# A change to a kernel

A Trainium2 kernel in raw Bass. Each change is traced through the code before it is run; then its result is given, and at the end why.

## The inputs

From the reference program:

~~~python
kernel_name = 'mk_flamingo_gated_d1_seqx_r8_0f966a'
~~~

The reference program's inputs, by name, type and shape:

~~~text
x: float32 [8, 256, 128]
ctx_1024: float32 [8, 64, 128]
g_xattn: float32 [1]
g_ffn: float32 [1]
L0_xattn_Wq: float32 [128, 128]
L0_xattn_Wkv: float32 [128, 256]
L0_xattn_Wout: float32 [128, 128]
L0_xattn_bout: float32 [128]
L0_ffn_Wg: float32 [128, 8]
L0_ffn_bg: float32 [8]
L0_ffn_W1: float32 [8, 128, 512]
L0_ffn_W2: float32 [8, 128, 512]
L0_ffn_W3: float32 [8, 512, 128]
~~~

## The kernel

This version passes the check below. Parts that the changes do not touch are left out, as marked.

~~~python
import concourse.bass as bass
from concourse import mybir
from contextlib import ExitStack
def flamingo_gated_block(nc, x, ctx, g_xattn, g_ffn, wq, wk, wv, wout, bout, wg, bg, w1, w2, w3,
                         slots_dram, answers_dram, out):
    fp32, bf16 = mybir.dt.float32, mybir.dt.bfloat16
    i32, u32 = mybir.dt.int32, mybir.dt.uint32
    ALU = mybir.AluOpType
    ACT = mybir.ActivationFunctionType
    AX = mybir.AxisListType
    B, N, D = x.shape
    M = ctx.shape[1]
    HEADS, HD = 16, 8
    PAIRS = HEADS // 2
    UP = 4
    UNITS = 2 * B
    KEYS = M + N
    T = B * N
    TILES = T // 128
    GROUPS = ((0, 1), (1, 1), (2, 2), (4, 2), (6, 2))
    GROUP_OF = [g for g, (_, n) in enumerate(GROUPS) for _ in range(n)]
    STORES = B // 2
    E, _, H = w1.shape
# ... lines 24 to 35 left out
    VB = 18
    VBLKS = 3 * PAIRS * 2
    VW = 32
    C_ID, C_IDX, C_W, C_MEAN, C_RSTD = D, D + 1, D + 3, D + 5, D + 7
    ROW = D + 8
# ... lines 41 to 45 left out
    with es:
        def sb(name, shape, dt=fp32):
            return es.enter_context(nc.sbuf_tensor(name, shape, dt))
        def sem(name):
            return es.enter_context(nc.semaphore(name))
        PS = es.enter_context(nc.psum_tensor("PS", [128, 8, 512], fp32))
        xs = sb("xs", [128, TILES, ROW])
        kst = sb("kst", [128, B * PAIRS * KEYS], bf16)
        qst = sb("qst", [128, B * PAIRS * N], bf16)
        pt = sb("pt", [128, 2, 2 * UP, 512])
        vp = sb("vp", [128, B * VBLKS * VB + VW])
        kp = sb("kp", [128, 3, B, KEYS], bf16)
        qp = sb("qp", [128, 3, B, N], bf16)
# ... lines 59 to 65 stand in the diff
        mean = sb("mean", [128, 128])
        bg2 = sb("bg2", [128, 2, E])
        gx = sb("gx", [128, 1])
        gf = sb("gf", [128, 1])
        tgx = sb("tgx", [128, 1])
        tgf = sb("tgf", [128, 1])
        ident = sb("ident", [128, 128])
# ... lines 73 to 83 left out
        veps = sb("veps", [128, TILES])
        rstd = sb("rstd", [128, TILES])
        veps2 = sb("veps2", [128, 2, 2])
        mx = sb("mx", [128, 2, 2, 2 * UP])
        mxb = sb("mxb", [128, 2, 2, 2, 2, UP], bf16)
        mrow = sb("mrow", [128, 2, N], bf16)
# ... lines 90 to 95 stand in the diff
        lab = sb("lab", [128, 2, 2, E], bf16)
        run = sb("run", [128, 2, E], bf16)
        run1 = sb("run1", [128, E], bf16)
# ... lines 99 to 106 left out
        pace = sb("pace", [128, 4])
        wt = sb("wt", [128, 2, 3, ST_TILES])
        ptf = pt[:, 1, :, :].rearrange("p b c -> p (b c)")
        hcat = ptf[:, 0:B * KEYS].rearrange("p (b k) -> p b k", k=KEYS)
        o = B * KEYS
        xn = [ptf[:, o + 2 * D * i:o + 2 * D * i + 2 * D].rearrange("p (t d) -> p t d", d=D) for i in range(2)]
        o += 4 * D
        ctxs = ptf[:, o:o + 4 * D].rearrange("p (t d) -> p t d", d=D)
        rq = [work[:, N * i:N * i + N] for i in range(3)]
        rk = [work[:, 3 * N + KEYS * i:3 * N + KEYS * i + KEYS] for i in range(3)]
# ... lines 117 to 123 stand in the diff
        def keys_of(r, g):
            b0, n = GROUPS[g]
            return kst[r, b0 * PAIRS * KEYS:(b0 + n) * PAIRS * KEYS].rearrange("p (g b k) -> p g b k", g=PAIRS, b=n)
# ... lines 127 to 159 left out
        small_in = sem("small_in")
        zeros_set = sem("zeros_set")
        vp_zeroed = sem("vp_zeroed")
        vp_set = sem("vp_set")
        fixed_set = sem("fixed_set")
        consts = sem("consts")
        cast = sem("cast")
        bias_scaled = sem("bias_scaled")
# ... lines 168 to 171 left out
        rstd_ready = sem("rstd_ready")
# ... lines 173 to 179 left out
        v_ready = sem("v_ready")
# ... lines 181 to 188 left out
        v_done = sem("v_done")
        stack_in = [sem(f"stack_in{g}") for g in range(len(GROUPS))]
# ... lines 191 to 200 left out
        ot_done = sem("ot_done")
        oT_ready = sem("oT_ready")
        rec_done = sem("rec_done")
        att_done = sem("att_done")
        attT_ready = sem("attT_ready")
        attT_done = sem("attT_done")
        y_ready = sem("y_ready")
        x1_done = sem("x1_done")
# ... lines 209 to 217 stand in the diff
        e01_done = sem("e01_done")
        pos_ready = sem("pos_ready")
        wts_done = sem("wts_done")
        dest_ready = sem("dest_ready")
        halfway = sem("halfway")
# ... lines 223 to 225 left out
        ex_in = [sem(f"ex_in{e}") for e in range(E)]
# ... lines 227 to 235 left out
        added = sem("added")
        stored = sem("stored")
# ... lines 238 to 244 stand in the diff
        AT_MAX = -2 * SL + 2
        AT_SPLIT = -SL
        AT_MT = -SL + 3
        AT_MROW = -SL + 4
# ... lines 249 to 255 left out
        AT_NORM = 2 * SL + 4
        AT_ATTT = 2 * SL + 6
        AT_ATTC = 2 * SL + 8
        AT_PROJ = 2 * SL + 10
# ... lines 260 to 279 stand in the diff
        def batch_due(tick, slot, at, late_at=None):
            U = due(tick, slot, at)
            if U in EVERY and U % 2 and (late_at is None or U // 2 < LATE):
                return U // 2
            if late_at is not None:
                U = due(tick, slot, late_at)
                if U in EVERY and U % 2 and U // 2 >= LATE:
                    return U // 2
# ... lines 288 to 297 stand in the diff
            bank = (7, 0, 1)[s] if e == E - 1 else 6 + e % 2
            return PS[0:n, bank, 128 * s:128 * s + D]
        def positions_at(b):
            return POS_LATE if b >= LATE else POS
# ... lines 302 to 336 left out
        def _(sp):
            def load_tokens(g):
                b0, n = GROUPS[g]
                sp.dma_start(xs[:, 2 * b0:2 * (b0 + n), 0:D], x_tiles(x)[:, 2 * b0:2 * (b0 + n), :]).then_inc(x_in[g], 16)
            load_tokens(0)
# ... lines 342 to 353 stand in the diff
            load_parts(sp, load_k, KPART, 0, (0,))
            load_parts(sp, load_q, QPART, 0, (1,))
            load_parts(sp, load_k, KPART, 0, (1,))
            load_parts(sp, load_q, QPART, 0, (2,))
# ... lines 358 to 361 left out
            def load_maxima(U):
                gp, i, g0 = place(U)
                sp.wait_ge(mrow_done, U + 1)
                sp.dma_start(queries_of(slice(FIXED, 128, 4 * RPD), gp)[:, g0:g0 + UP, i, :],
                             mrow[0:4 * UP, U % 2, :]).then_inc(m_in[U % 2], 16)
            def load_expert(e):
                if e >= 2:
                    sp.wait_ge(h_ready, HC * (e - 1))
                sp.dma_start(w1s[:, e % 2, :], w1[e]).then_inc(wx_in[e % 2], 16)
                sp.dma_start(w2s[:, e % 2, :], w2[e]).then_inc(wx_in[e % 2], 16)
                if e >= 2:
                    sp.wait_ge(yo_ready, ST_TILES * (e - 1))
                sp.dma_start(w3s[:, e % 2, :, :], w3[e].rearrange("(c p) d -> p c d", p=128)
                             ).then_inc(w3_in[e % 2], 16)
            def store_tokens(g):
                sp.wait_ge(x1_done, 2 * g + 2)
                sp.dma_start(x_tiles(out)[:, 4 * g:4 * g + 4, :], xs[:, 4 * g:4 * g + 4, 0:D]).then_inc(stored, 16)
# ... lines 379 to 399 left out
            for i in range(2):
                sp.wait_ge(sent[i], 16 * 4 * B // 2)
            sp.wait_ge(st_ready, UP * UNITS)
# ... lines 403 to 411 left out
            sp.wait_ge(stored, 16 * STORES)
            sp.wait_ge(added, 16 * ST_TILES * E)
        @block.gpsimd
        def _(pool):
            nc.gpsimd.memset(ident[:, :], 0.0).then_inc(consts, 1)
            pool.wait_ge(consts, 1)
# ... lines 418 to 423 stand in the diff
                b0, n = GROUPS[g]
                t0, t1 = 2 * b0, 2 * (b0 + n)
                pool.wait_ge(stat, 2 * t1)
                nc.gpsimd.tensor_scalar(veps[:, t0:t1], mv[:, t0:t1, 1], 1.0, EPS, ALU.mult, ALU.add
                                        ).then_inc(eps_added, 1)
                pool.wait_ge(eps_added, g + 1)
                nc.gpsimd.tensor_tensor(rstd[:, t0:t1], veps[:, t0:t1], half[:, 0:t1 - t0], ALU.pow
                                        ).then_inc(rstd_ready, 1)
            def third_parts(b):
                pool.wait_ge(q2_done, b + 1)
                nc.gpsimd.tensor_tensor(qp[:, 2, b, :], rq[b % 3], qp[:, 1, b, :], ALU.subtract).then_inc(q3_done, 1)
                pool.wait_ge(k2_done, b + 1)
                nc.gpsimd.tensor_tensor(kp[:, 2, b, :], rk[b % 3], kp[:, 1, b, :], ALU.subtract).then_inc(k3_done, 1)
            rstd_of(0)
            nc.gpsimd.memset(maskb[:, :], 0.0).then_inc(consts, 1)
            nc.gpsimd.memset(ones[:, :], 1.0).then_inc(consts, 1)
            nc.gpsimd.memset(halves[:, :, :], 0.0).then_inc(consts, 1)
            nc.gpsimd.memset(blank[:, :, :], 0.0).then_inc(consts, 1)
            rstd_of(1)
            pool.wait_ge(consts, 7)
            for i, p0 in enumerate((0, 64)):
                if i:
                    pool.wait_ge(consts, 9)
                mv_, hv = maskb[p0:p0 + 64, :], halves[p0:p0 + 64, :, :]
                nc.gpsimd.affine_select(out=mv_, in_=mv_, compare_op=ALU.is_ge, fill=MASKED, base=0,
                                        pattern=[[-1, 128]], channel_multiplier=1).then_inc(consts, 1)
                nc.gpsimd.affine_select(out=hv, in_=hv, compare_op=ALU.not_equal, fill=1.0, base=0,
                                        pattern=[[64, 2], [-1, 128]], channel_multiplier=1).then_inc(consts, 1)
            pool.wait_ge(consts, 11)
# ... lines 453 to 458 left out
            pool.wait_ge(vp_set, 4)
            rstd_of(2)
# ... lines 461 to 466 stand in the diff
                                    pattern=[[1, 128]], channel_multiplier=-1).then_inc(consts, 1)
            nc.gpsimd.iota(iotak[:, :, :], pattern=[[0, 4], [1, E]], base=0, channel_multiplier=0,
# ... lines 469 to 478 stand in the diff
                if b == 0:
                    pool.wait_ge(bias_scaled, 1)
                    pool.wait_ge(xn_ready, B)
                bv = bb[:, :]
# ... lines 483 to 486 left out
            def clear_slots(n):
                if n == 0:
                    pool.wait_ge(consts, N_CONSTS)
                nc.gpsimd.dma_start(slots.rearrange("(p n) c -> p n c", p=128)[:, CLEAR * n:CLEAR * n + CLEAR, :],
                                    blank[:, :, :]).then_inc(dram_zero, 16)
            def select(U, i):
                pool.wait_ge(exp_done, UP * U + UP // 2 * (i + 1))
                v = pt[:, U % 2, UP * i:UP * i + UP, :]
                last = v[:, :, 0:128].rearrange("p h (c q) -> p h c q", c=2)
                nc.gpsimd.affine_select(out=last, in_=last, compare_op=ALU.is_ge, fill=0.0, base=64,
                                        pattern=[[0, UP], [0, 2], [1, 64]], channel_multiplier=-1).then_inc(sel_done, 1)
                mid = v[:, :, 320:448]
                nc.gpsimd.affine_select(out=mid, in_=mid, compare_op=ALU.is_ge, fill=0.0, base=0,
                                        pattern=[[0, UP], [1, 128]], channel_multiplier=-1).then_inc(sel_done, 1)
            def norm_batch(b):
# ... lines 502 to 504 left out
                pool.wait_ge(eps_added, len(GROUPS) + b + 1)
                nc.gpsimd.tensor_tensor(beside(b, C_RSTD, 1)[:, :, 0], veps2[:, b % 2, :], half[:, 0:2], ALU.pow
                                        ).then_inc(rstd_ready, 1)
            def send_rows(b, n):
                k, t = n // 2, n % 2
                if n == 0:
                    if b == 0:
                        pool.wait_ge(dram_zero, 16 * (SLOTS // 128 // CLEAR))
                    pool.wait_ge(dest_ready, b + 1)
                    pool.wait_ge(rstd_ready, len(GROUPS) + b + 1)
                nc.gpsimd.indirect_dma_start(
                    out=slots, out_offset=bass.IndirectOffsetOnAxis(
                        ap=dest[:, b % 2, 2 * t + k:2 * t + k + 1], axis=0),
                    in_=xs[:, 2 * b + t, :], in_offset=None,
                    bounds_check=SLOTS - 1, oob_is_err=False).then_inc(sent[b % 2], 16)
            for tick in range(-1, UNITS + 7):
                for slot in range(SL):
# ... lines 522 to 526 left out
                        if (U := due(tick, slot, AT_SEL[i])) in EVERY:
                            select(U, i)
# ... lines 529 to 540 stand in the diff
                    pool.wait_ge(stored, 16 * STORES)
                else:
                    pool.wait_ge(added, 16 * ST_TILES * e)
                for s in range(ST_TILES):
                    pool.wait_ge(yr_done, ST_TILES * e + s + 1)
                    n = 128 if s < ST_TILES - 1 else LAST
                    nc.gpsimd.indirect_dma_start(
# ... lines 548 to 550 left out
                        bounds_check=T - 1, oob_is_err=False, compute_op=ALU.add).then_inc(added, 16)
        @block.scalar
        def _(act):
# ... lines 554 to 556 left out
            act.dma_start(xs[:, 4:8, 0:D], x_tiles(x)[:, 4:8, :]).then_inc(x_in[2], 16)
# ... lines 558 to 565 left out
            nc.scalar.copy(hcat[:, :, 0:M], PS[:, 7, :].rearrange("p (b m) -> p b m", m=M)).then_inc(ctxT_done, 1)
            def tokens_turned(b):
                act.wait_ge(tr_ready, b + 1)
                nc.scalar.copy(hcat[:, b, M:KEYS], PS[:, b % 2, 0:N]).then_inc(hT_ready, 1)
            tokens_turned(0)
            tokens_turned(1)
            for b in range(B):
                act.wait_ge(q_ready, b + 1)
                nc.scalar.copy(qp[:, 0, b, :], PS[:, 2 + b % 2, 0:N]).then_inc(q1_done, 1)
                act.wait_ge(k_ready, b + 1)
                nc.scalar.copy(kp[:, 0, b, :], PS[:, 4 + b % 2, 0:KEYS]).then_inc(k1_done, 1)
                act.wait_ge(rq_done, b + 1)
                nc.scalar.copy(qp[:, 1, b, :], rq[b % 3]).then_inc(q2_done, 1)
                act.wait_ge(v_ready, b + 1)
# ... lines 580 to 582 left out
                nc.scalar.copy(vplaces(0, 128, b, 0, 2), v[:, 0:256].rearrange("p (g q d) -> p g q d", q=2, d=HD))
                nc.scalar.copy(vplaces(64, 128, b, 2, 1),
                               PS[64:128, 6 + b % 2, 256:384].rearrange("p (g q d) -> p g q d", q=2, d=HD)
# ... lines 586 to 592 stand in the diff
                act.wait_ge(mT_ready, U + 1)
                if U >= 2:
                    act.wait_ge(m_in[U % 2], 16 * (U // 2))
                nc.scalar.copy(mrow[0:4 * UP, U % 2, :], MT[0:4 * UP, :]).then_inc(mrow_done, 1)
            def exponentials(U, p):
                if p == 0 and U >= 2:
                    act.wait_ge(pv_done, U - 1)
                act.wait_ge(st_ready, UP * U + p + 1)
                nc.scalar.activation(pt[:, U % 2, 2 * p:2 * p + 2, :], PS[:, 4:6, :], ACT.Exp, scale=SCALE
                                     ).then_inc(exp_done, 1)
            def values_out(V):
                act.wait_ge(pv_done, V + 1)
                if V == 0:
                    act.wait_ge(q3_done, B)
# ... lines 607 to 621 stand in the diff
                        if (U := due(tick, slot, AT_EXP + 4 * p)) in EVERY:
# ... lines 623 to 634 stand in the diff
                        if b == B - 1:
                            nc.scalar.activation(gate[:, 0, 0:1], tgf[:, :], ACT.Silu)
            def tokens_in(e):
# ... lines 638 to 640 left out
                nc.scalar.copy(xT[:, e % 2, :], PS[:, e % 2, 0:CAP]).then_inc(xT_done, 1)
            tokens_in(0)
            for e in range(E):
                for c in range(HC):
# ... lines 645 to 650 left out
                    nc.scalar.activation(gate[:, n % 2, :], PS[:, 2 + n % 2, 0:CAP], ACT.Silu).then_inc(gate_done, 1)
        @block.vector
        def _(dve):
            nc.vector.memset(zeros[:, :], 0.0).then_inc(zeros_set, 1)
            nc.vector.memset(vp[:, 0:B // 2 * VBLKS * VB], 0.0).then_inc(vp_zeroed, 1)
# ... lines 656 to 666 left out
            def norm_tokens(b):
                dve.wait_ge(rstd_ready, GROUP_OF[b] + 1)
# ... lines 669 to 689 left out
            stats_of(0)
            stats_of(1)
# ... lines 692 to 697 stand in the diff
            for b in range(B):
                parts(b)
                if b + 3 < B:
                    norm_tokens(b + 3)
# ... lines 702 to 707 stand in the diff
                a = 2 * (n % 2)
                nc.vector.tensor_reduce(mx[:, U % 2, 0, 2 * p:2 * p + 2], PS[:, a:a + 2, 0:192], axis=AX.X, op=ALU.max)
                nc.vector.tensor_reduce(mx[:, U % 2, 1, 2 * p:2 * p + 2], PS[:, a:a + 2, 192:512], axis=AX.X,
                                        op=ALU.max).then_inc(max_done, 1)
            def split_maxima(U, step):
                m = mx[:, U % 2, :, :].rearrange("p t (g q) -> p t q g", q=2)
                if step == 0:
                    dve.wait_ge(max_done, UP * (U + 1))
# ... lines 716 to 718 left out
                if step == 1:
                    dve.wait_ge(split_done, 2 * U + 1)
                    nc.vector.tensor_tensor(mxb[:, U % 2, :, :, 1, :], m, mxb[:, U % 2, :, :, 0, :], ALU.subtract
# ... lines 722 to 728 stand in the diff
                if b >= 2 and V % 2 == 0:
                    dve.wait_ge(attT_ready, b - 1)
                for t in range(2):
# ... lines 732 to 738 stand in the diff
            def tokens_norm(b, step):
                base = S_STAT + 4 * b
                if step == 0:
                    dve.wait_ge(y_ready, b + 1)
                    if b == 0:
# ... lines 744 to 751 stand in the diff
                        nc.vector.bn_stats(stats[:, i, :], xs[:, 2 * b + i, 0:D]).then_inc(stat, 1)
                if step == 2:
                    for i in range(2):
                        dve.wait_ge(stat, base + i + 1)
                        nc.vector.bn_aggr(xs[:, 2 * b + i, C_MEAN:C_MEAN + 2], stats[:, i, :]).then_inc(stat, 1)
# ... lines 757 to 766 stand in the diff
                if step == 1:
                    dve.wait_ge(route, r + 1)
                    for t in range(2):
                        c = nc.vector.max(top[:, t, :], lg[:, t, :])
                    c.then_inc(route, 1)
                if step == 2:
                    dve.wait_ge(route, r + 2)
                    for t in range(2):
                        c = nc.vector.max_index(topi[:, t, :], top[:, t, :], lg[:, t, :])
                    c.then_inc(route, 1)
                    nc.vector.tensor_tensor(d01[:, :], top[:, :, 1], top[:, :, 0], ALU.subtract).then_inc(d01_ready, 1)
                if step == 3:
                    dve.wait_ge(route, r + 3)
                    nc.vector.tensor_copy(beside(b, C_IDX, TOPK), topi[:, :, 0:TOPK]).then_inc(route, 1)
                if step == 4:
                    if b == 0:
                        dve.wait_ge(consts, N_CONSTS)
                    dve.wait_ge(route, r + 4)
                    iv = beside(b, C_IDX, TOPK)
                    nc.vector.tensor_tensor(oh[:, :, :].rearrange("p (t k) e -> p t k e", k=TOPK),
# ... lines 787 to 789 left out
                                            ALU.is_equal).then_inc(route, 1)
                if step == 5:
                    dve.wait_ge(route, r + 5)
# ... lines 793 to 807 left out
            def destinations(b, step):
                wr = S_WTS * b
                if step == 0:
                    dve.wait_ge(e01_done, b + 1)
                    nc.vector.tensor_scalar(s01[:, :], e01[:, :], 1.0, None, ALU.add).then_inc(wts_done, 1)
                if step == 1:
                    dve.wait_ge(wts_done, wr + 1)
                    nc.vector.reciprocal(beside(b, C_W, 1)[:, :, 0], s01[:, :]).then_inc(wts_done, 1)
                    dve.wait_ge(pos_ready, b + 1)
                    pv = positions_at(b)
                    nc.vector.tensor_tensor(ohp[:, :, :].rearrange("p (t k) e -> p t k e", k=TOPK),
# ... lines 819 to 821 left out
                                            ALU.mult).then_inc(wts_done, 1)
                if step == 2:
                    dve.wait_ge(wts_done, wr + 3)
                    nc.vector.tensor_tensor(beside(b, C_W + 1, 1)[:, :, 0], beside(b, C_W, 1)[:, :, 0], e01[:, :], ALU.mult)
                    nc.vector.tensor_reduce(posk[:, :], ohp[:, :, :], axis=AX.X, op=ALU.add).then_inc(wts_done, 1)
                if step == 3:
                    dve.wait_ge(wts_done, wr + 4)
                    nc.vector.tensor_scalar(over[:, :], posk[:, :], float(CAP), float(NEVER), ALU.is_gt, ALU.mult)
                    nc.vector.scalar_tensor_tensor(slotf[:, :].rearrange("p (t k) -> p t k", k=TOPK),
                                                   beside(b, C_IDX, TOPK), float(CAP),
                                                   posk[:, :].rearrange("p (t k) -> p t k", k=TOPK), ALU.mult, ALU.add
                                                   ).then_inc(wts_done, 1)
                if step == 4:
                    dve.wait_ge(wts_done, wr + 5)
                    if b >= 2:
                        dve.wait_ge(sent[b % 2], 16 * 4 * (b // 2))
                    nc.vector.scalar_tensor_tensor(dest[:, b % 2, :], slotf[:, :], -1.0, over[:, :], ALU.add, ALU.add
                                                   ).then_inc(dest_ready, 1)
# ... lines 840 to 847 stand in the diff
                    for p in range(UP):
                        if (U := due(tick, slot, AT_MAX + 4 * p)) in EVERY:
# ... lines 850 to 865 left out
            def gated(e, c):
                n = HC * e + c
                dve.wait_ge(gate_done, n + 1)
                nc.vector.tensor_tensor(hid[:, e % 2, c, :], PS[:, 4 + n % 2, 0:CAP], gate[:, n % 2, :],
                                        ALU.mult).then_inc(hid_done, 1)
# ... lines 871 to 917 left out
        def _(pe):
            def transpose(src, n, bank):
                for i in range(n):
                    c = nc.tensor.transpose(PS[:, bank, 128 * i:128 * i + 128], src[:, i, :], ident[:, :])
                return c
# ... lines 923 to 927 left out
            pe.wait_ge(consts, 2)
            pe.wait_ge(ctx_in, 16)
# ... lines 930 to 935 stand in the diff
                pe.wait_ge(hT_ready, b + 1)
                if b >= 2:
                    pe.wait_ge(rq_done, b - 1)
                nc.tensor.matmul(PS[:, 2 + b % 2, 0:N], wqs[:, :], hcat[:, b, M:KEYS], start=True, stop=True
                                 ).then_inc(q_ready, 1)
                if b >= 2:
# ... lines 942 to 952 stand in the diff
            def keep_active(bank, n):
                ov = ones[:, :]
# ... lines 955 to 990 left out
                c.then_inc(s_ready, 1)
            def scores_t(U, p):
# ... lines 993 to 999 stand in the diff
                    pe.wait_ge(exp_done, n)
                for k0, (c0, c1, q0) in zip((0, 128, 192), PT_COLS):
# ... lines 1002 to 1006 left out
            def values(V, step):
                b, g0 = V // 2, UP * (V % 2)
                if step == 0:
                    pe.wait_ge(sel_done, 4 * (V + 1))
                    if V >= 1:
                        pe.wait_ge(ot_done, V)
                    pe.wait_ge(mrow_done, min(V + 3, UNITS))
                chunk = step // 2
                c0, c1, q0 = PT_COLS[chunk]
# ... lines 1016 to 1022 left out
            def maxima_t(U):
                pe.wait_ge(split_done, 2 * (U + 1))
                if U == 0:
                    pe.wait_ge(v_done, B)
                if U >= 1:
                    pe.wait_ge(mrow_done, U)
                if U >= 3:
                    pe.wait_ge(ot_done, U - 2)
# ... lines 1031 to 1036 left out
            def turn_values(V):
                pe.wait_ge(ot_done, V + 1)
                if V >= 1:
# ... lines 1040 to 1052 stand in the diff
                for t in range(2):
                    c = nc.tensor.transpose(MISC[:, 128 * t:128 * t + 128], att[:, b % 2, t, :], ident[:, :])
# ... lines 1055 to 1085 stand in the diff
                    pe.wait_ge(max_done, UP * UNITS)
                pos = positions_at(b)
                cur, rn = lab[:, b % 2, :, :], run[:, b % 2, :]
# ... lines 1089 to 1092 left out
                nc.tensor.matmul(pos[:, 1, :], ones[:, :], rn, start=False, stop=True).then_inc(pos_ready, 1)
            pe.wait_ge(consts, 11)
# ... lines 1095 to 1109 stand in the diff
                        if (U := due(tick, slot, AT_S1 + 4 * p)) in EVERY:
                            scores(U, p)
# ... lines 1112 to 1117 stand in the diff
                            pe.wait_ge(max_done, UP * UNITS)
                        keep_active(1, 2)
# ... lines 1120 to 1124 left out
                    if (V := due(tick, slot, AT_OT)) in EVERY:
                        turn_values(V)
                    if (b := batch_due(tick, slot, AT_ATTT)) in BATCHES:
# ... lines 1128 to 1137 stand in the diff
            for n in range(4):
                pe.wait_ge(halfway, n + 1)
# ... lines 1140 to 1221 left out
~~~

## The check

Each version is built for the chip and then run in the instruction-level simulator with its race detector on. The run must end, and the outputs must be finite and agree with the reference within bounds. A version can fail by a data race, a semaphore race, a deadlock, NaN or inf, wrong values, a read of memory that it has not written, or a refusal by the build. The simulator fills memory that was never written with NaN and refuses most reads of bytes that still belong to an earlier tile.

## Change 1, to the kernel above

~~~diff
--- before.py
+++ after.py
@@ -59,7 +59,7 @@
         wqs = sb("wqs", [128, D])
         wks = sb("wks", [128, D])
         wvs = sb("wvs", [128, D])
-        wos = sb("wos", [128, D])
+        wos = sb("wos", [128, D + E])
         bb = sb("bb", [128, D])
         wgs = sb("wgs", [128, E])
         wgc = sb("wgc", [128, E])
@@ -90,6 +90,9 @@
         work = sb("work", [128, 3 * (N + KEYS)])
         rec = sb("rec", [128, 2, UP, 2])
         lg = sb("lg", [128, 2, E])
+        lg0 = sb("lg0", [128, 2, E])
+        xg = sb("xg", [128, TILES, E])
+        std = sb("std", [128, TILES])
         top = sb("top", [128, 2, 8])
         topi = sb("topi", [128, 2, 8], u32)
         oh = sb("oh", [128, 4, E])
@@ -117,7 +120,7 @@
         att = work[:, 0:4 * D].rearrange("p (a t d) -> p a t d", a=2, t=2)
         ots = work[:, 2 * N:4 * N].rearrange("p (a n) -> p a n", a=2)
         attT = work[:, 4 * N:5 * N]
-        h2t = work[:, 5 * N:6 * N]
+        wT = ptf[:, B * KEYS + 4 * D:B * KEYS + 6 * D]
         slots = bass.AP(tensor=answers_dram.tensor, offset=answers_dram.offset, ap=[[ROW, SLOTS], [1, ROW]])
         def beside(b, c, n):
             return xs[:, 2 * b:2 * b + 2, c:c + n]
@@ -209,9 +212,14 @@
         tanh_done = sem("tanh_done")
         wg_mean = sem("wg_mean")
         wgc_done = sem("wgc_done")
-        h2T_ready = sem("h2T_ready")
-        h2T_done = sem("h2T_done")
-        lg_ready = sem("lg_ready")
+        mean_set = sem("mean_set")
+        wg_in = sem("wg_in")
+        std_ready = sem("std_ready")
+        xg_done = sem("xg_done")
+        wT_ready = sem("wT_ready")
+        wT_done = sem("wT_done")
+        wgp_ready = sem("wgp_ready")
+        wgp_done = sem("wgp_done")
         route = sem("route")
         lab_ready = sem("lab_ready")
         d01_ready = sem("d01_ready")
@@ -238,7 +246,7 @@
         S_ROUTE = 7
         S_WTS = 5
         S_STAT = 2 * TILES
-        N_CONSTS = 16
+        N_CONSTS = 15
         EVERY, BATCHES = range(UNITS), range(B)
         SL = 16
         AT_S1 = -2 * SL
@@ -260,20 +268,17 @@
         AT_X1 = 2 * SL + 12
         AT_STAT = (2 * SL + 13, 2 * SL + 15)
         AT_RSTD = 2 * SL + 15
-        AT_H2T = 3 * SL + 6
-        AT_H2C = 3 * SL + 8
-        AT_LG = 3 * SL + 10
-        AT_TOP = (3 * SL + 12, 3 * SL + 13, 3 * SL + 15, 4 * SL, 4 * SL + 1, 4 * SL + 3, 4 * SL + 5, 4 * SL + 6)
-        AT_E01 = 4 * SL + 4
-        AT_POS = 4 * SL + 13
-        AT_DEST = (4 * SL + 8, 4 * SL + 15, 5 * SL, 5 * SL + 1, 5 * SL + 2)
-        AT_SENT = (5 * SL + 8, 5 * SL + 10, 5 * SL + 16, 5 * SL + 18)
+        AT_TOP = (3 * SL + 2, 3 * SL + 3, 3 * SL + 5, 3 * SL + 6, 3 * SL + 7, 3 * SL + 9, 3 * SL + 11, 3 * SL + 12)
+        AT_E01 = 3 * SL + 6
+        AT_POS = 3 * SL + 10
+        AT_DEST = (3 * SL + 8, 3 * SL + 13, 3 * SL + 14, 3 * SL + 15, 4 * SL)
+        AT_SENT = (4 * SL + 8, 4 * SL + 10, 4 * SL + 16, 4 * SL + 18)
         LATE = B - 2
-        LATE_TOP = tuple(3 * SL + 12 + i // 2 for i in range(8))
-        LATE_E01 = 3 * SL + 14
-        LATE_POS = 3 * SL + 15
-        LATE_DEST = (3 * SL + 15, 4 * SL, 4 * SL + 1, 4 * SL + 1, 4 * SL + 2)
-        LATE_SENT = ((4 * SL + 3, 4 * SL + 4, 4 * SL + 20, 4 * SL + 21), (4 * SL + 3, 4 * SL + 4, 4 * SL + 5, 4 * SL + 6))
+        LATE_TOP = tuple(3 * SL + i // 2 for i in range(8))
+        LATE_E01 = 3 * SL + 2
+        LATE_POS = 3 * SL + 3
+        LATE_DEST = (3 * SL + 3, 3 * SL + 4, 3 * SL + 5, 3 * SL + 5, 3 * SL + 6)
+        LATE_SENT = tuple(3 * SL + 7 + i for i in range(4))
         def due(tick, slot, at):
             n = SL * tick + slot - at
             return n // SL if n % SL == 0 else None
@@ -288,10 +293,14 @@
             return None
         O = PS[:, 6, 0:N]
         MT = PS[:, 6, N:2 * N]
-        OT = PS[:, 7, 0:N].rearrange("p (t j c) -> p t j c", t=2, j=UP)
         MISC = PS[:, 7, N:2 * N]
-        LOGITS = PS[:, 7, 0:2 * E].rearrange("p (t e) -> p t e", e=E)
-        POS = PS[:, 7, 2 * E:4 * E].rearrange("p (t e) -> p t e", e=E)
+        PROJ0 = 2 * N - 2 * (D + E)
+        PROJ = PS[:, 7, PROJ0:2 * N].rearrange("p (t c) -> p t c", t=2)
+        POS = PS[:, 7, 0:2 * E].rearrange("p (t e) -> p t e", e=E)
+        OROWS = VW * (UP - 1) + VB
+        def turned(t, c, dims):
+            v = PS[:, 7, OROWS * t + c:OROWS * t + c + 1]
+            return bass.AP(tensor=v.tensor, offset=v.offset, ap=[v.ap[0], *dims])
         POS_LATE = PS[:, 0, 0:2 * E].rearrange("p (t e) -> p t e", e=E)
         PT_COLS = ((64, 320, 0), (320, 512, 64), (0, 64, 192))
         def answers(e, s, n):
@@ -342,12 +351,13 @@
             for w, s in ((wq, wqs), (wk, wks)):
                 sp.dma_start(s[:, :], w).then_inc(w_in, 16)
             load_tokens(1)
+            sp.dma_start(wgs[:, :], wg).then_inc(wg_in, 16)
             load_tokens(3)
             load_tokens(4)
-            for s, w in ((gx, g_xattn.partition_broadcast(128)), (gf, g_ffn.partition_broadcast(128)), (wgs, wg),
+            for s, w in ((gx[:, :], g_xattn.partition_broadcast(128)), (gf[:, :], g_ffn.partition_broadcast(128)),
                          (bg2[:, 0, :], bg.partition_broadcast(128)), (bg2[:, 1, :], bg.partition_broadcast(128)),
-                         (wos, wout), (bb, bout.partition_broadcast(128))):
-                sp.dma_start(s[:, :], w).then_inc(small_in, 16)
+                         (wos[:, 0:D], wout), (bb[:, :], bout.partition_broadcast(128))):
+                sp.dma_start(s, w).then_inc(small_in, 16)
             sp.wait_ge(fixed_set, 2)
             sp.wait_ge(zeros_set, 1)
             load_parts(sp, load_q, QPART, 0, (0,))
@@ -418,6 +428,7 @@
             nc.gpsimd.affine_select(out=ident[:, :], in_=ident[:, :], compare_op=ALU.not_equal, fill=1.0, base=0,
                                     pattern=[[-1, 128]], channel_multiplier=1).then_inc(consts, 1)
             nc.gpsimd.memset(half[:, :], -0.5).then_inc(consts, 1)
+            nc.gpsimd.memset(mean[:, :], 1.0 / D).then_inc(mean_set, 1)
             nc.gpsimd.memset(qst[:, 0:PAIRS * N].bitcast(fp32), 0.0).then_inc(fixed_set, 1)
             nc.gpsimd.memset(kst[:, 0:PAIRS * KEYS], -1.0).then_inc(fixed_set, 1)
             def rstd_of(g):
@@ -461,6 +472,8 @@
             third_parts(0)
             rstd_of(3)
             rstd_of(4)
+            pool.wait_ge(rstd_ready, len(GROUPS))
+            nc.gpsimd.tensor_tensor(std[:, :], veps[:, :], rstd[:, :], ALU.mult).then_inc(std_ready, 1)
             for b in range(1, B):
                 third_parts(b)
             nc.gpsimd.affine_select(out=tri[:, :], in_=ones[:, :], compare_op=ALU.is_ge, fill=0.0, base=0,
@@ -469,10 +482,9 @@
                            allow_small_or_imprecise_dtypes=True).then_inc(consts, 1)
             nc.gpsimd.iota(xs[:, :, C_ID:C_ID + 1].bitcast(i32), pattern=[[128, TILES], [0, 1]], base=0,
                            channel_multiplier=1).then_inc(consts, 1)
-            nc.gpsimd.memset(mean[:, :], 1.0 / D).then_inc(consts, 1)
             nc.gpsimd.iota(blank[:, :, D:D + 1].bitcast(i32), pattern=[[0, CLEAR], [0, 1]], base=NEVER,
                            channel_multiplier=0).then_inc(consts, 1)
-            pool.wait_ge(small_in, 16 * 7)
+            pool.wait_ge(small_in, 16 * 6)
             pool.wait_ge(tanh_done, 1)
             nc.gpsimd.tensor_scalar(bb[:, :], bb[:, :], tgx[:, 0:1], None, ALU.mult).then_inc(bias_scaled, 1)
             def add_bias(b):
@@ -529,12 +541,10 @@
                     if (b := batch_due(tick, slot, AT_RSTD)) in BATCHES:
                         norm_batch(b)
                     for n in range(4):
-                        for late in LATE_SENT:
-                            b = batch_due(tick, slot, AT_SENT[n], late[n])
-                            if b in BATCHES and LATE_SENT[max(b - LATE, 0)] is late:
-                                send_rows(b, n)
-                                if b == B - 1:
-                                    nc.gpsimd.memset(pace[:, n:n + 1], 0.0).then_inc(halfway, 1)
+                        if (b := batch_due(tick, slot, AT_SENT[n], LATE_SENT[n])) in BATCHES:
+                            send_rows(b, n)
+                            if b == B - 1:
+                                nc.gpsimd.memset(pace[:, n:n + 1], 0.0).then_inc(halfway, 1)
             tokens = out.rearrange("b n d -> (b n) d")
             for e in range(E):
                 if e == 0:
@@ -586,7 +596,7 @@
                                ).then_inc(v_done, 1)
                 if b + 2 < B:
                     tokens_turned(b + 2)
-            act.wait_ge(small_in, 16 * 7)
+            act.wait_ge(small_in, 16 * 6)
             nc.scalar.activation(tgx[:, :], gx[:, :], ACT.Tanh)
             nc.scalar.activation(tgf[:, :], gf[:, :], ACT.Tanh).then_inc(tanh_done, 1)
             def maxima_row(U):
@@ -607,15 +617,12 @@
                     act.wait_ge(k3_done, B)
                 if V >= 2:
                     act.wait_ge(oT_ready, V - 1)
-                nc.scalar.copy(ots[:, V % 2, :], O).then_inc(ot_done, 1)
+                nc.scalar.copy(ots[0:OROWS, V % 2, :], PS[0:OROWS, 6, 0:N]).then_inc(ot_done, 1)
             def attention_out(b):
                 act.wait_ge(attT_ready, b + 1)
                 if b >= 1:
                     act.wait_ge(y_ready, b)
                 nc.scalar.copy(attT, MISC).then_inc(attT_done, 1)
-            def tokens_turned_again(b):
-                act.wait_ge(h2T_ready, b + 1)
-                nc.scalar.copy(h2t, MISC).then_inc(h2T_done, 1)
             for tick in range(-1, UNITS + 7):
                 for slot in range(SL):
                     for p in range(UP):
@@ -623,12 +630,13 @@
                             exponentials(U, p)
                     if (U := due(tick, slot, AT_MROW)) in EVERY:
                         maxima_row(U)
+                    if tick == -1 and slot == 11:
+                        act.wait_ge(wT_ready, 1)
+                        nc.scalar.copy(wT, PS[:, 5, 0:2 * D]).then_inc(wT_done, 1)
                     if (U := due(tick, slot, AT_OTS)) in EVERY:
                         values_out(U)
                     if (b := batch_due(tick, slot, AT_ATTC)) in BATCHES:
                         attention_out(b)
-                    if (b := batch_due(tick, slot, AT_H2C)) in BATCHES:
-                        tokens_turned_again(b)
                     if (b := batch_due(tick, slot, AT_E01, LATE_E01)) in BATCHES:
                         act.wait_ge(d01_ready, b + 1)
                         nc.scalar.activation(e01[:, :], d01[:, :], ACT.Exp).then_inc(e01_done, 1)
@@ -692,6 +700,8 @@
             norm_tokens(0)
             norm_tokens(1)
             stats_of(2)
+            dve.wait_ge(wg_mean, 1)
+            nc.vector.tensor_tensor(wgc[:, :], wgs[:, :], PS[:, 6, 3 * D:3 * D + E], ALU.subtract).then_inc(wgc_done, 1)
             norm_tokens(2)
             nc.vector.tensor_copy(identb[:, :], ident[:, :])
             nc.vector.memset(run[:, 0, :], 0.0).then_inc(cast, 1)
@@ -702,6 +712,12 @@
                 second_part(b)
                 if b < 2:
                     stats_of(3 + b)
+            dve.wait_ge(std_ready, 1)
+            dve.wait_ge(v_done, B)
+            sv = std[:, :]
+            nc.vector.tensor_tensor(xg[:, :, :], PS[:, 7, 3 * D:4 * D].rearrange("p (t e) -> p t e", e=E),
+                                    bass.AP(tensor=sv.tensor, offset=sv.offset, ap=[sv.ap[0], [1, TILES], [0, E]]),
+                                    ALU.mult).then_inc(xg_done, 1)
             def maxima(U, p):
                 n = UP * U + p
                 dve.wait_ge(s_ready, n + 1)
@@ -722,7 +738,7 @@
                                             ).then_inc(split_done, 1)
             def invert(V):
                 dve.wait_ge(oT_ready, V + 1)
-                nc.vector.reciprocal(rec[:, :, :, :], OT[:, :, :, HD:2 * HD + 2:HD + 1]).then_inc(rec_done, 1)
+                nc.vector.reciprocal(rec[:, :, :, :], turned(0, HD, ([OROWS, 2], [VW, UP], [HD + 1, 2]))).then_inc(rec_done, 1)
             def normalize(V):
                 b, g0 = V // 2, UP * (V % 2)
                 dve.wait_ge(rec_done, V + 1)
@@ -732,7 +748,7 @@
                     rv = rec[:, t, :, :]
                     c = nc.vector.tensor_tensor(
                         att[:, b % 2, t, 2 * HD * g0:2 * HD * (g0 + UP)].rearrange("p (j q d) -> p j q d", q=2, d=HD),
-                        OT[:, t, :, 0:2 * HD + 2].rearrange("p j (q d) -> p j q d", q=2)[:, :, :, 0:HD],
+                        turned(t, 0, ([VW, UP], [HD + 1, 2], [1, HD])),
                         bass.AP(tensor=rv.tensor, offset=rv.offset, ap=[rv.ap[0], [2, UP], [1, 2], [0, HD]]),
                         ALU.mult)
                 c.then_inc(att_done, 1)
@@ -744,8 +760,11 @@
                         dve.wait_ge(tanh_done, 1)
                     dve.wait_ge(bias_added, b + 1)
                     v = beside(b, 0, D)
-                    nc.vector.scalar_tensor_tensor(v, MISC.rearrange("p (t d) -> p t d", t=2), tgx[:, 0:1], v,
-                                                   ALU.mult, ALU.add).then_inc(x1_done, 1)
+                    nc.vector.scalar_tensor_tensor(v, PROJ[:, :, 0:D], tgx[:, 0:1], v, ALU.mult, ALU.add)
+                    if b == 0:
+                        dve.wait_ge(wgp_done, 1)
+                    nc.vector.scalar_tensor_tensor(lg0[:, :, :], PROJ[:, :, D:D + E], tgx[:, 0:1],
+                                                   xg[:, 2 * b:2 * b + 2, :], ALU.mult, ALU.add).then_inc(x1_done, 1)
                 if step == 1:
                     dve.wait_ge(x1_done, b + 1)
                     for i in range(2):
@@ -757,10 +776,10 @@
             def top_two(b, step):
                 r = S_ROUTE * b
                 if step == 0:
-                    dve.wait_ge(lg_ready, b + 1)
+                    dve.wait_ge(x1_done, b + 1)
                     dve.wait_ge(rstd_ready, len(GROUPS) + b + 1)
                     for t in range(2):
-                        c = nc.vector.scalar_tensor_tensor(lg[:, t, :], LOGITS[:, t, :],
+                        c = nc.vector.scalar_tensor_tensor(lg[:, t, :], lg0[:, t, :],
                                                            xs[:, 2 * b + t, C_RSTD:C_RSTD + 1], bg2[:, t, :],
                                                            ALU.mult, ALU.add)
                     c.then_inc(route, 1)
@@ -840,8 +859,13 @@
             for tick in range(-2, UNITS + 7):
                 for slot in range(SL):
                     if tick == -1 and slot == 13:
-                        dve.wait_ge(wg_mean, 1)
-                        nc.vector.tensor_tensor(wgc[:, :], wgs[:, :], PS[:, 5, 0:E], ALU.subtract).then_inc(wgc_done, 1)
+                        dve.wait_ge(wgp_ready, 1)
+                        nc.vector.tensor_copy(wos[:, D:D + E], PS[:, 5, 2 * D:2 * D + E])
+                        dve.wait_ge(xg_done, 1)
+                        bv = PS[:, 5, 2 * D + E:2 * D + 2 * E]
+                        nc.vector.tensor_tensor(xg[:, :, :], xg[:, :, :],
+                                                bass.AP(tensor=bv.tensor, offset=bv.offset,
+                                                        ap=[bv.ap[0], [0, TILES], [1, E]]), ALU.add).then_inc(wgp_done, 1)
                     for step in range(2):
                         if (U := due(tick, slot, AT_SPLIT + step)) in EVERY:
                             split_maxima(U, step)
@@ -930,6 +954,9 @@
             transpose(ctxs, 4, 7).then_inc(ctxT_ready, 1)
             turn_tokens_in(0)
             turn_tokens_in(1)
+            pe.wait_ge(mean_set, 1)
+            pe.wait_ge(wg_in, 16)
+            nc.tensor.matmul(PS[:, 6, 3 * D:3 * D + E], mean[:, :], wgs[:, :], start=True, stop=True).then_inc(wg_mean, 1)
             pe.wait_ge(w_in, 48)
             pe.wait_ge(ctxT_done, 1)
             for b in range(B):
@@ -942,11 +969,18 @@
                     pe.wait_ge(rk_done, b - 1)
                 nc.tensor.matmul(PS[:, 4 + b % 2, 0:KEYS], wks[:, :], hcat[:, b, :], start=True, stop=True
                                  ).then_inc(k_ready, 1)
+                if b == 0:
+                    pe.wait_ge(wgc_done, 1)
                 if b >= 2:
                     pe.wait_ge(v_done, b - 1)
                 for i, k0 in enumerate((0, 128, 192)):
                     c = nc.tensor.matmul(PS[:, 6 + b % 2, 128 * i:128 * i + 128], hcat[:, b, k0:k0 + 128], wvs[:, :],
                                          start=True, stop=True)
+                if b % 2:
+                    for i in range(4):
+                        tok = hcat[:, b - 1 + i // 2, M + 128 * (i % 2):M + 128 * (i % 2) + 128]
+                        c0 = 3 * D + 2 * E * (b - 1) + E * i
+                        c = nc.tensor.matmul(PS[:, 7, c0:c0 + E], tok, wgc[:, :], start=True, stop=True)
                 c.then_inc(v_ready, 1)
                 if b + 2 < B:
                     turn_tokens_in(b + 2)
@@ -993,7 +1027,7 @@
                 gp, i, g0 = place(U)
                 if p == 0:
                     if U == 0:
-                        pe.wait_ge(wgc_done, 1)
+                        pe.wait_ge(wgp_done, 1)
                     pe.wait_ge(m_in[U % 2], 16 * (U // 2 + 1))
                 n = UP * U + p
                 if n >= 1:
@@ -1040,13 +1074,11 @@
                     pe.wait_ge(att_done, V)
                 if V % 2 == 0 and V >= 2:
                     pe.wait_ge(x1_done, V // 2)
-                if V % 2 == 0 and V >= 4:
-                    pe.wait_ge(wts_done, S_WTS * (V // 2 - 2) + 3)
-                if V % 2 and V >= 3:
-                    pe.wait_ge(route, S_ROUTE * ((V - 3) // 2) + 1)
+                if V % 2 and V >= 3 and (V - 3) // 2 < LATE:
+                    pe.wait_ge(wts_done, S_WTS * ((V - 3) // 2) + 3)
                 for t in range(2):
-                    c = nc.tensor.transpose(PS[:, 7, 128 * t:128 * t + 128], ots[:, V % 2, 128 * t:128 * t + 128],
-                                            ident[:, :])
+                    c = nc.tensor.transpose(PS[:, 7, OROWS * t:OROWS * t + OROWS],
+                                            ots[0:OROWS, V % 2, 128 * t:128 * t + 128], ident[0:OROWS, 0:OROWS])
                 c.then_inc(oT_ready, 1)
             def turn_attention(b):
                 pe.wait_ge(att_done, 2 * b + 2)
@@ -1055,31 +1087,17 @@
                 c.then_inc(attT_ready, 1)
             def project(b):
                 pe.wait_ge(attT_done, b + 1)
-                if b == 0:
-                    pe.wait_ge(small_in, 16 * 7)
                 for t in range(2):
-                    c = nc.tensor.matmul(MISC[:, 128 * t:128 * t + 128], attT[:, 128 * t:128 * t + 128], wos[:, :],
+                    c = nc.tensor.matmul(PROJ[:, t, :], attT[:, 128 * t:128 * t + 128], wos[:, :],
                                          start=True, stop=True)
                 c.then_inc(y_ready, 1)
-            def turn_tokens(b):
-                pe.wait_ge(x1_done, b + 1)
-                pe.wait_ge(att_done, min(2 * b + 3, UNITS))
-                for t in range(2):
-                    c = nc.tensor.transpose(MISC[:, 128 * t:128 * t + 128], xs[:, 2 * b + t, 0:D], ident[:, :])
-                c.then_inc(h2T_ready, 1)
-            def logits(b):
-                pe.wait_ge(h2T_done, b + 1)
-                for t in range(2):
-                    c = nc.tensor.matmul(LOGITS[:, t, :], h2t[:, 128 * t:128 * t + 128], wgc[:, :],
-                                         start=True, stop=True)
-                c.then_inc(lg_ready, 1)
             def positions(b):
                 if b == 0:
                     pe.wait_ge(consts, N_CONSTS)
                 pe.wait_ge(lab_ready, b + 1)
                 pe.wait_ge(route, S_ROUTE * b)
                 if b < LATE:
-                    pe.wait_ge(x1_done, b + 2)
+                    pe.wait_ge(att_done, 2 * b + 3)
                 elif b > LATE:
                     pe.wait_ge(wts_done, S_WTS * (b - 1) + 3)
                 else:
@@ -1095,15 +1113,24 @@
             pe.wait_ge(cast, 1)
             pe.wait_ge(fixed_set, 2)
             pe.wait_ge(rq_done, B)
-            def gate_means():
-                pe.wait_ge(consts, N_CONSTS)
-                pe.wait_ge(small_in, 16 * 7)
+            def turn_weights():
+                pe.wait_ge(small_in, 16 * 6)
+                pe.wait_ge(bias_scaled, 1)
                 pe.wait_ge(rk_done, B)
-                nc.tensor.matmul(PS[:, 5, 0:E], mean[:, :], wgs[:, :], start=True, stop=True).then_inc(wg_mean, 1)
+                nc.tensor.transpose(PS[:, 5, 0:D], wos[:, 0:D], ident[:, :])
+                nc.tensor.transpose(PS[:, 5, D:2 * D], bb[:, :], ident[:, :]).then_inc(wT_ready, 1)
+            def project_gate():
+                pe.wait_ge(wT_done, 1)
+                for i in range(2):
+                    c = nc.tensor.matmul(PS[:, 5, 2 * D + E * i:2 * D + E * i + E], wT[:, D * i:D * i + D], wgc[:, :],
+                                         start=True, stop=True)
+                c.then_inc(wgp_ready, 1)
             for tick in range(-2, UNITS + 7):
                 for slot in range(SL):
                     if tick == -1 and slot == 10:
-                        gate_means()
+                        turn_weights()
+                    if tick == -1 and slot == 12:
+                        project_gate()
                     for p in range(UP):
                         if (U := due(tick, slot, AT_S2 + 4 * p)) in EVERY:
                             scores_t(U, p)
@@ -1112,6 +1139,7 @@
                     if tick <= 1 and slot % 4 == 0:
                         if tick == -2 and slot == 0:
                             pe.wait_ge(v_done, B)
+                            pe.wait_ge(xg_done, 1)
                         keep_active(7, 2 if tick <= 0 else 1)
                     if UNITS - 2 <= tick <= UNITS + 2 and slot % 4 == 0:
                         if tick == UNITS - 2 and slot == 0:
@@ -1128,10 +1156,6 @@
                         turn_attention(b)
                     if (b := batch_due(tick, slot, AT_PROJ)) in BATCHES:
                         project(b)
-                    if (b := batch_due(tick, slot, AT_H2T)) in BATCHES:
-                        turn_tokens(b)
-                    if (b := batch_due(tick, slot, AT_LG)) in BATCHES:
-                        logits(b)
                     if (b := batch_due(tick, slot, AT_POS, LATE_POS)) in BATCHES:
                         positions(b)
             keep_active(1, 8)
~~~

### Trace

1. Hunks in order.
 - Buffers: `wos` widens to D+E; `lg0`, `xg`, `std` are new; `h2t` goes; `wT` is laid over `ptf`.
 - Semaphores: the three h2T/lg ones go; eight new ones come. `N_CONSTS` becomes 15.
 - Slots: routing, positions, destinations and sends move earlier.
 - Bank 7: `OT` is packed at a pitch of OROWS; `PROJ` and `turned` are new views, and `POS` moves to column 0.
 - SP: `wgs` gets `wg_in`; `small_in` has six loads.
 - Pool: `mean` is set early, `std` is added, the send loop is simplified.
 - ACT: `wT` copy, shorter `ots` copy, no h2t copy.
 - DVE: early `wgc`, `xg`, `wos` tail, `lg0`.
 - PE: early mean matmul, token-by-gate matmuls, `turn_weights`, `project_gate`, changed waits.

2. Sizes. KEYS is 320 with N=256, so M=64; GROUPS covers B=8; TILES=16, UNITS=16, LATE=6. D=128 by the head layout. The rearrange of 128 columns to TILES by E needs E=8. SBUF grows by 32+64+512+64 = 672 bytes per partition, which is small.

3. Counts. `consts` gets ident 2, half 3, four memsets 7, four selects 11, tri 12, iotak 13, id iota 14, blank iota 15. That is `N_CONSTS`; the waits on 7, 9 and 11 precede the removed memset. `small_in` gets gx, gf, two bg, wout, bout: 96, equal to the waits of Pool, ACT and PE.

4. Can the mean matmul in bank 6 collide with v of batch 0? PE writes columns 384:392 after `mean_set` and `wg_in`; DVE subtracts after `wg_mean`. PE issues q and k of batch 0 into banks 2 and 4, then waits `wgc_done` before writing bank 6. DVE needs nothing from PE's b loop before that point, since it has only two memsets, `stats_of(0)` to `stats_of(2)` and the first norms ahead. Closed in both directions.

5. Token-by-gate columns: b=1 gives c0=384..408 for i=0..3; b=3 starts at 416; b=7 ends at 512. Tile t=2(b-1)+i lands at 384+8t, matching `(t e)`. v occupies 0:384, so later v writes leave them. The Trainium skill's PSUM page says a starting matmul clears bits, not data. `v_done, b - 1` orders bank 7 against ACT. DVE reads after `v_done, B`, and PE's `keep_active(7)` waits `xg_done`.

6. Does `std` exist in time? Pool waits `rstd_ready, 5`, its own five groups, then multiplies veps by rstd, giving sqrt(var+eps). `stats_of(4)` is issued by DVE at b=1, before its `std_ready` wait. No cycle. Algebra: normalized tokens times centred weights times std equal x·wgc, because the centred columns cancel the mean.

7. Bias and weights. wos transposed as lhsT yields wos·wgc; bb is equal in all rows, so its transpose yields the scaled bias·wgc in every partition. `bias_scaled` precedes the PE read. `lg0 = PROJ*tgx + xg` then equals x1·wgc, including the scaled bias once.

8. `wT` lies at ptf 3072:3328, the old `ctxs`. PE turned ctxs long before `wT_ready`. Exponentials of U=1 overwrite it only after `st_ready`, and `scores_t(0,0)` waits `wgp_done`, later than the matmuls that read wT. Bank 5: `rk_done, B` frees it, ACT copies, PE waits `wT_done`, DVE reads after `wgp_ready`, scores wait `wgp_done`.

9. Could tick -1 deadlock? PE slot 10 turns, ACT slot 11 copies, PE slot 12 projects ahead of its slot's scores, DVE slot 13 reads. DVE's maxima of U=1 at slots 2, 6, 10 need PE scores at 0, 4, 8. Pool reaches `bias_scaled` without this loop. The slot of `scores_t(0,0)` is left out; it would have to fall after project_gate. The printed lines do not place it before.

10. Is the packed OT right? OROWS=114; two tiles fill 0:228. The largest read is 114+96+17=227. PROJ starts at 512-272=240, so no overlap. `invert` starts at 8 with steps 114, 32, 9; `normalize` uses 32, 9, 1 from 114t. Both match the old indexing. The transposes read 114 rows of `ots`, exactly those ACT writes, with a 114-square identity.

11. Bank 7 in steady state. For batch b, V=2b+1 is turned, normalized, then attention is turned after `att_done, 2b+2`; ACT copies; project waits `attT_done`; DVE reads both PROJ parts, the last incrementing `x1_done`. V=2b+2 waits `x1_done, b+1`. positions(b), tick 2b+4 slot 10, waits `att_done, 2b+3`. DVE reads POS with the third `wts_done`; V=2b+3 waits 5b+3. For b=0 that is V=3 on 3; for b=5, V=13 on 28. b=6 and 7 use bank 0, so V=15 needs none. The removed even-V wait is covered by the odd V before it.

12. PE positions at slot 10 may wait for labels issued on DVE at slot 9. DVE's slot 10 maxima need scores issued at slot 8, and x1 at slot 12 occurs only in odd ticks. No cycle. Late batches: e01 at 3SL+2 follows d01 at 3SL+1; positions at +3, its reader at +4.

13. `lg0` is written in tick 2b+3 and read in tick 2b+4, before the next write in tick 2b+5. The wos tail copy has no increment, but the following DVE op carries `wgp_done`; the ScalarE/VectorE queues are strict FIFO by the Trainium skill's PSUM page. PE has waited for it before project(0). xg's second pass waits `xg_done`, and its reader waits `wgp_done`.

14. Sends: b=5 ends at tick 16 slot 2, b=6 starts at tick 16 slot 7. dest for b=7 waits 192 on `sent[1]`, covering batches 1, 3, 5. b=0 now sends at tick 5 slot 8 after `dram_zero`. The lines that place `clear_slots` are left out, so nothing printed shows them later than that.

15. Weighing: every shown bank handover and count closes. The riskiest new access is POS sharing columns with the packed OT, closed by the odd-V `wts_done` wait. What remains are unseen slots of `scores_t` and the clears, and rounding in the routing logits. The forecast is a pass.

Verdict before the run: it passes the check (chance of passing: 80 in 100).

### Result

The version passed the check.

## Why change 1 passed

A near version failed with a data race:

~~~text
PsumBankConflict: PSUM bank conflict (core 0): Activation READ(PS) and the earlier DVE READ(PS) both use PSUM bank 7, partitions 0-31, and nothing orders them: the earlier instruction is DVE instruction #78 and engine Activation is only synchronized with DVE instructions through #75.
Prior Instruction I-1409 : DVE TensorTensor wait:S[v_ready]>=8 out=[dt.float32@xg_set:[[128, 128], [1, 128]]] in=[dt.float32@PS_set+3968:[[4096, 128], [1, 128]], dt.float32@std_set:[[16, 128], [1, 16], [0, 8]]] op=AluOpType.mult  update:S[xg_done]++1
[cut]
~~~

From that version to this one:

~~~diff
--- before.py
+++ after.py
@@ -714,5 +714,5 @@
                     stats_of(3 + b)
             dve.wait_ge(std_ready, 1)
-            dve.wait_ge(v_ready, B)
+            dve.wait_ge(v_done, B)
             sv = std[:, :]
             nc.vector.tensor_tensor(xg[:, :, :], PS[:, 7, 3 * D:4 * D].rearrange("p (t e) -> p t e", e=E),
~~~

The fragile place is the end of the projection loop, where two engines read PSUM bank 7. For odd `b`, PE puts v into bank `6 + b % 2`, so batch 7 uses bank 7. The gate products sit in columns 384:512 of that same bank, and one increment, `c.then_inc(v_ready, 1)`, announces both. ACT waits `v_ready, b + 1` and copies v. DVE reads `PS[:, 7, 3 * D:4 * D]` for `xg`.

The line that keeps it right is `dve.wait_ge(v_done, B)`: DVE starts only after ACT's batch 7 copies. The near version has `dve.wait_ge(v_ready, B)` there, so PE releases ACT and DVE together. Its message names the DVE TensorTensor I-1409 with `S[v_ready]>=8` against an Activation READ of bank 7, partitions 0-31. The part of the message that is printed gives the ACT instruction no id; it is likely a copy of v for batch 7.

The columns are disjoint and both accesses are reads. The rule, from the message and the Trainium skill's PSUM page, is that two engines must not touch one bank and quadrant together, reads included. PE's next use of bank 7 is held by `pe.wait_ge(xg_done, 1)`.

On a chip. No chip run of this version is shown, and a pass in the simulator leaves that open.

The trace in hindsight. The forecast was right. Step 5 decided it: it cites "DVE reads after `v_done, B`" and PE's wait on `xg_done`. It does not say that `v_done` rather than `v_ready` is what keeps DVE's read apart from ACT's read of the same bank, and step 15 ranks the POS columns as riskier. Recounted: batch 7 gives c0 = 480 and ends at 512; the odd-V wait is 3 at V=3 and 28 at V=13; the packed OT is read up to column 227 and PROJ starts at 240. Steps 9 and 14 rested on left-out lines, the slot of `scores_t` and the placing of `clear_slots`; the pass settles both for the simulator.

To carry over. When a change puts a new result into spare columns of a PSUM bank that another engine still reads, and one increment of the producer releases both readers, check that one of the two is ordered after the other's completion, as here by `v_done`, not only after the producer's: disjoint columns and two reads still conflict.
